# A change to a kernel

A Trainium2 kernel in raw Bass. Each change is traced through the code before it is run; then its result is given, and at the end why.

## The inputs

From the reference program:

~~~python
kernel_name = 'mk_vit_tower_d4_tok_img768_r4_236d19'
~~~

The reference program's inputs, by name, type and shape:

~~~text
x: float32 [16, 3, 96, 96]
L0_tok_W: float32 [768, 192]
L0_tok_b: float32 [192]
L0_attn_w_qkv: float32 [576, 192]
L0_attn_b_qkv: float32 [576]
L0_attn_w_proj: float32 [192, 192]
L0_attn_b_proj: float32 [192]
L0_ffn_w_gate: float32 [192, 16]
L0_ffn_expert_bias: float32 [16]
L0_ffn_wg: float32 [16, 192, 384]
L0_ffn_wu: float32 [16, 192, 384]
L0_ffn_wd: float32 [16, 384, 192]
L0_ffn_swg: float32 [192, 384]
L0_ffn_swu: float32 [192, 384]
L0_ffn_swd: float32 [384, 192]
L1_attn_Wq: float32 [192, 192]
L1_attn_bq: float32 [192]
L1_attn_Wk: float32 [192, 192]
L1_attn_bk: float32 [192]
L1_attn_Wv: float32 [192, 192]
L1_attn_bv: float32 [192]
L1_ffn_wq: float32 [192, 192]
L1_ffn_bq: float32 [192]
L1_ffn_wk: float32 [192, 192]
L1_ffn_bk: float32 [192]
L1_ffn_wv: float32 [192, 192]
L1_ffn_bv: float32 [192]
L1_ffn_wo: float32 [192, 192]
L1_ffn_bo: float32 [192]
L1_ffn_ln1_g: float32 [192]
L1_ffn_ln1_b: float32 [192]
L1_ffn_ln2_g: float32 [192]
L1_ffn_ln2_b: float32 [192]
L1_ffn_fc1_w: float32 [768, 192]
L1_ffn_fc1_b: float32 [768]
L1_ffn_fc2_w: float32 [192, 768]
L1_ffn_fc2_b: float32 [192]
L1_ffn_r_ln_g: float32 [192]
L1_ffn_r_ln_b: float32 [192]
L1_ffn_r_in_w: float32 [128, 192]
L1_ffn_r_in_b: float32 [128]
L1_ffn_r_o1_w: float32 [128, 256]
L1_ffn_r_o1_b: float32 [128]
L1_ffn_r_o2_w: float32 [64, 128]
L1_ffn_r_o2_b: float32 [64]
L1_ffn_r_o3_w: float32 [4, 64]
L1_ffn_r_o3_b: float32 [4]
L1_ffn_lra_down: float32 [3, 64, 192]
L1_ffn_lra_up: float32 [3, 192, 64]
L2_attn_A: float32 [192, 16]
L2_attn_W_delta: float32 [192, 192]
L2_attn_delta_bias: float32 [192]
L2_attn_W_B: float32 [3072, 192]
L2_attn_W_C: float32 [3072, 192]
L2_ffn_Wg: float32 [128, 192]
L2_ffn_e_bias: float32 [128]
L2_ffn_W_gate_up: float32 [128, 192, 928]
L2_ffn_W_down: float32 [128, 464, 192]
L2_ffn_Wsg: float32 [192, 928]
L2_ffn_Wsu: float32 [192, 928]
L2_ffn_Wsd: float32 [928, 192]
L3_attn_W_qkv: float32 [192, 576]
L3_attn_b_qkv: float32 [576]
L3_attn_W_proj: float32 [192, 192]
L3_attn_b_proj: float32 [192]
L3_ffn_gate_w: float32 [192, 16]
L3_ffn_gate_b: float32 [16]
L3_ffn_fc1_w: float32 [16, 192, 384]
L3_ffn_fc1_b: float32 [16, 384]
L3_ffn_ln_w: float32 [16, 384]
L3_ffn_ln_b: float32 [16, 384]
L3_ffn_fc2_w: float32 [16, 384, 192]
L3_ffn_fc2_b: float32 [16, 192]
~~~

## The kernel

This version passes the check below. Parts that the changes do not touch are left out, as marked.

~~~python
from contextlib import ExitStack
import numpy as np
import concourse.bass as bass
from concourse import mybir
F32 = mybir.dt.float32
F32R = mybir.dt.float32r
U32 = mybir.dt.uint32
BF16 = mybir.dt.bfloat16
ALU = mybir.AluOpType
ACT = mybir.ActivationFunctionType
AX = mybir.AxisListType
IMAGES, SEQ, DIM = 16, 36, 192
TOKENS = IMAGES * SEQ
Q = 96
HALF = TOKENS // 2
# ... lines 16 to 18 left out
TILE = 96
TILES = TOKENS // TILE
HEADS, HEAD_DIM = 12, 16
# ... lines 22 to 26 left out
BRIDGE = 2
STEP = 4
ZEROS = 6
SETS = 2
EPS = 1e-5
R = 128
# ... lines 33 to 39 stand in the diff
    _m["groups"] = -(-_steps // (SETS * _m["group"]))
    _m["blocks"] = STEP * (SETS * _m["group"] * _m["groups"] + 1)
MAX_BLOCKS = max(_m["blocks"] for _m in MOE.values())
SPARE = 8 * TILE * (TILES + 1)
GROUPS = {
    "const": [("ident", 128, 128), ("ones", 128, 128), ("mean192", 128, 256), ("before", 128, 128), ("upto", 128, 128),
# ... lines 46 to 56 left out
            ("rin", 128, 2 * 128), ("rinb", 128, 1), ("ro1", 128, 2 * 128), ("ro1b", 128, 1),
            ("ro2", 128, 64), ("ro2b", 64, 1), ("ro3", 64, 4), ("ro3b", 128, 4),
            ("ldown", 128, 2 * DIM), ("lup01", 128, 256), ("lup2", 64, 256)],
# ... lines 60 to 66 stand in the diff
    def __init__(self, nc, ctx, dram):
        self.nc, self.dram, self.of_layer = nc, dram, []
        self.h, self.xn = (ctx.enter_context(nc.sbuf_tensor(x, [128, 2, TOKENS], F32)) for x in ("h", "xn"))
        self.psum = ctx.enter_context(nc.psum_tensor("bank", [128, 8 * 512], F32))
        self.bank = [self.psum[:, 512 * i:512 * i + 512] for i in range(8)]
        self.loaded = {g: ctx.enter_context(nc.semaphore(f"loaded_{g}")) for g in GROUPS}
# ... lines 73 to 76 left out
        self.p, self.full, self.packed = {}, {}, {}
# ... lines 78 to 86 left out
        self.rows_bf = {k: ctx.enter_context(nc.sbuf_tensor(f"rows_bf{k}", [128, R, k], BF16))
                        for k in (2, 4, 6)}
        self.iota_bf = ctx.enter_context(nc.sbuf_tensor("iota_bf", [128, MAX_BLOCKS], BF16))
        self.x_rows = {k: nc.dram_tensor(f"x_rows_{k}", [TILE * (TILES + 1), 256 + m["experts"]], F32, kind="Internal").ap()
                       for k, m in MOE.items()}
        self.y_rows = {k: nc.dram_tensor(f"y_rows_{k}", [SPARE + R * m["blocks"], DIM], F32, kind="Internal").ap()
                       for k, m in MOE.items()}
        self.shifts = nc.dram_tensor("shifts", [16, DIM], F32, kind="Internal").ap()
        self.fc2_b = ctx.enter_context(nc.sbuf_tensor("fc2_b", [16, DIM], F32))
        self.shared_in = {k: ctx.enter_context(nc.semaphore(f"shared_in_{k}")) for k in ("L0", "L2")}
# ... lines 97 to 101 left out
    def sem(self, name):
        s = self.nc.alloc_semaphore(name)
        self.of_layer.append(s)
        return s
    def load_table(self, func):
        at = self.table_loads
        self.table_loads += 1
        self.nc.scalar.activation(self.unread[:, at:at + 1], self.p["ones"][:, 0:1], func)
# ... lines 110 to 113 left out
def cols(ap, n):
    return ap.rearrange("p (n m) -> p n m", n=n)
def spread(ap, axis, n):
    a = ap.unsqueeze(axis)
    shape = list(a.shape)
    shape[axis] = n
    return a.broadcast_to(shape)
def half_of(u):
    return slice(64 * (u % 2), 64 * (u % 2) + 64)
# ... lines 123 to 126 left out
        mm = pe.matmul(out[half_of(u), :], by_feature[:, 128:DIM], moving, start=True, stop=True)
# ... lines 128 to 130 left out
    def link(ins):
        count[0] += 1
        ins.then_inc(sem, 1)
        eng.wait_ge(sem, count[0])
    return link
def load_all(T):
    nc = T.nc
    with ExitStack() as ctx:
# ... lines 139 to 145 left out
        def _(sp):
# ... lines 147 to 155 left out
            rows = T.y_rows["L2"][8 * TILE:SPARE, :].rearrange("(i p k) d -> p i k d", p=TILE, k=8)
# ... lines 157 to 163 left out
            dve.tensor_copy(T.ones_bf[:, :], T.p["ones"])
            dve.tensor_copy(T.before_bf[:, :], T.p["before"])
# ... lines 166 to 179 left out
        def _(act):
            for u in range(4):
                m, s = u // 2, HALF * (u % 2)
                act.wait_ge(products, u + 1)
                act.activation(T.h[:, m, s:s + HALF], T.bank[u][:, 0:HALF], ACT.Identity,
                               bias=T.p["tokb"][:, m:m + 1])
def wake(T, bank, n):
    for _ in range(n):
        T.nc.tensor.matmul(bank[:, :], T.p["ones"], T.packed["const"][:, 0:512], start=True, stop=True)
def layer_norm(T, name, x, out, meanwhile=None, on_pool=None, affine=(), func=None, again=None):
    nc = T.nc
    HT, mean = TILES // 2, cols(T.p["mean192"], 2)
    with ExitStack() as ctx:
        xc = ctx.enter_context(nc.sbuf_tensor(f"{name}_xc", [128, 2, TOKENS], F32))
        sq = ctx.enter_context(nc.sbuf_tensor(f"{name}_sq", [128, 2, TOKENS], F32))
        sd = ctx.enter_context(nc.sbuf_tensor(f"{name}_sd", [TILE, TILES], F32))
        inv = ctx.enter_context(nc.sbuf_tensor(f"{name}_inv", [TILE, TILES], F32))
# ... lines 197 to 205 left out
        centred = T.sem(f"{name}_centred")
        squared = T.sem(f"{name}_squared")
        variances = T.sem(f"{name}_variances")
        deviations = T.sem(f"{name}_deviations")
        inverted = T.sem(f"{name}_inverted")
# ... lines 211 to 311 left out
def linear(T, name, outs, terms, lhsT, rhs, by_act=None, by_dve=None, size=Q, after=None, on_pool=None, planes=False, bridge=0):
# ... lines 313 to 370 left out
def values_by_token(T, name, x, w, v, group, bias=None, clear=None):
# ... lines 372 to 407 left out
def wide_attention(T, name, qk, v, softmax_scale, linear_scale, take, size=Q):
    nc = T.nc
    per = PAIRS // 2
    with ExitStack() as ctx:
        sm = ctx.enter_context(nc.sbuf_tensor(f"{name}_sm", [PAIR, PAIRS, PAIR], F32))
        probs_t = ctx.enter_context(nc.sbuf_tensor(f"{name}_pt", [PAIR, PAIRS, PAIR], F32))
        mx = ctx.enter_context(nc.sbuf_tensor(f"{name}_mx", [PAIR, PAIRS], F32))
        total = ctx.enter_context(nc.sbuf_tensor(f"{name}_total", [PAIR, PAIRS], F32))
        sem = lambda what: T.sem(f"{name}_{what}")
# ... lines 417 to 489 left out
def head_attention(T, name, qk, wide, v, vb, att, sparse, also=None):
# ... lines 491 to 497 left out
        def sb(what, shape, dt=F32):
            return ctx.enter_context(nc.sbuf_tensor(f"{name}_{what}", shape, dt))
        sem = lambda what: T.sem(f"{name}_{what}")
# ... lines 501 to 671 left out
    RING = 9
    def __init__(self, T, ctx):
        nc, self.T, self.E, self.C = T.nc, T, MOE["L3"]["experts"], MOE["L3"]["chunks"]
        self.I = MOE["L3"]["width"]
        self.w = [ctx.enter_context(nc.sbuf_tensor(f"sw_w{j}", [128, self.C * DIM], F32)) for j in range(self.RING)]
        self.cols = [ctx.enter_context(nc.sbuf_tensor(f"sw_cols{j}", [128, self.C * 48], F32)) for j in range(self.RING)]
        self.shift = ctx.enter_context(nc.sbuf_tensor("sw_shift", [64, DIM], F32))
        self.loaded = [T.sem(f"sw_loaded{j}") for j in range(self.RING)]
        self.summed, self.shift_in, self.stored = (T.sem(f"sw_{x}") for x in ("summed", "shift_in", "stored"))
    def load(self, sp, first, end):
        for e in range(first, end):
            j = e % self.RING
            if e >= self.RING:
                sp.wait_ge(self.summed, e - self.RING + 1)
            sp.dma_start(self.w[j][:, :], self.T.dram["L3w2"][e, :, 0:self.C * DIM]).then_inc(self.loaded[j], 16)
            sp.dma_start(self.cols[j][:, :], self.T.dram["L3cols"][e, :, :]).then_inc(self.loaded[j], 16)
# ... lines 688 to 704 left out
        dve.tensor_tensor(self.T.fc2_b[:, :], self.T.p["L3b2"], bank[0:16, 0:DIM], ALU.add)
def head_projections(T, name, x, w, wv, qk, qkb, v, wide, router=None, extra=None):
    nc = T.nc
    VU, RING = IMAGES // 2, 4
    ring = T.bank[2:6]
    with ExitStack() as ctx:
        sem = lambda what: T.sem(f"{name}_{what}")
# ... lines 712 to 831 left out
    def __init__(self, T, ctx, y, yr, xa, bits):
        sb = lambda what, shape: ctx.enter_context(T.nc.sbuf_tensor(f"b1_{what}", shape, F32))
        self.T, self.y, self.yr, self.xa, self.bits = T, y, yr, xa, bits
        self.e, self.gb, self.h1 = (sb(x, [128, TOKENS]) for x in ("e", "gb", "h1"))
        self.h2, self.g, self.lg = sb("h2", [64, TOKENS]), sb("g", [128, IMAGES]), sb("lg", [128, 2, TOKENS])
        (self.xa_in, self.e_made, self.e_in, self.g_in, self.gb_in, self.h1_made, self.h1_in, self.h2_made, self.h2_in,
         self.logits_made, self.lg_in, self.chosen) = map(
            lambda x: T.sem(f"b1_{x}"), ("xa_in", "e_made", "e_in", "g_in", "gb_in", "h1_made", "h1_in", "h2_made", "h2_in",
                                         "logits_made", "lg_in", "chosen"))
        self.logit_bank = T.bank[0], T.bank[1], T.bank[6], T.bank[7]
# ... lines 842 to 897 left out
        for i, bank in enumerate(self.logit_bank):
# ... lines 899 to 919 left out
def biased(T, out, bias, func=ACT.Identity):
# ... lines 921 to 936 left out
        w2 = cols(p["l0proj"], 2)
# ... lines 938 to 950 left out
def layer1_block(T):
    nc, p = T.nc, T.p
    with ExitStack() as outer:
# ... lines 954 to 956 left out
        bits = outer.enter_context(nc.sbuf_tensor("b1_bits", [128, 2, TOKENS], F32))
        sel = outer.enter_context(nc.sbuf_tensor("b1_sel", [128, 2, TOKENS], F32))
        inv = outer.enter_context(nc.sbuf_tensor("b1_inv", [128, 2, TOKENS], F32))
        xa = outer.enter_context(nc.sbuf_tensor("b1_xa", [128, 2, TOKENS], F32))
        with ExitStack() as ctx:
            def sb(what, shape):
                return ctx.enter_context(nc.sbuf_tensor(f"b1_{what}", shape, F32))
# ... lines 964 to 981 left out
            def sb(what, shape):
                return ctx.enter_context(nc.sbuf_tensor(f"b1_{what}", shape, F32))
# ... lines 984 to 1003 left out
            def sb(what, shape):
                return ctx.enter_context(nc.sbuf_tensor(f"b1_{what}", shape, F32))
# ... lines 1006 to 1026 left out
        def sb(what, shape, dt=F32):
            return ctx.enter_context(nc.sbuf_tensor(f"ssm_{what}", shape, dt))
        sem = lambda what: T.sem(f"ssm_{what}")
# ... lines 1030 to 1041 left out
        loaded = [sem(f"loaded{i}") for i in range(NW)]
# ... lines 1043 to 1195 left out
class Experts:
    def __init__(self, T, key, ctx):
        nc, m = T.nc, MOE[key]
        self.T, self.key, self.ctx = T, key, ctx
        self.E, self.K, self.B, self.C = m["experts"], m["pairs"], m["blocks"], m["chunks"]
        self.I, self.group, self.groups = m["width"], m["group"], m["groups"]
# ... lines 1202 to 1207 left out
        self.rows_in = [self.sb(f"rows_in{s}", [R, STEP], U32) for s in range(SETS)]
        self.norm = self.sb("norm", [TILE, TILES])
        self.w1 = [self.sb(f"w1_{j}", [128, self.W1]) for j in range(STEP)]
        self.w2 = [self.sb(f"w2_{j}", [128, self.W2]) for j in range(STEP)]
        self.shift = [self.sb(f"shift{j}", [128, DIM]) for j in range(STEP if key == "L3" else 0)]
        self.xr = [self.sb(f"xr{j}", [R, 256 + self.E]) for j in range(SETS * STEP)]
        self.loaded = [T.sem(f"{key}_loaded{j}") for j in range(SETS * STEP)]
        self.gathered = [T.sem(f"{key}_gathered{j}") for j in range(SETS * STEP)]
        self.idx_in = T.sem(f"{key}_idx_in")
    def sb(self, what, shape, dt=F32):
        return self.ctx.enter_context(self.T.nc.sbuf_tensor(f"{self.key}_{what}", shape, dt))
    def load(self, sp, b, j):
        e = sp.value_load(self.plan[0:1, bass.ds(b, 1)], min_val=0, max_val=self.E - 1)
        sp.dma_start(self.w1[j][:, :], self.w1_d[bass.ds(e, 1), :, :].rearrange("e p n -> (e p) n")).then_inc(self.loaded[j], 16)
        sp.dma_start(self.w2[j][:, :], self.w2_d[bass.ds(e, 1), :, :].rearrange("e p n -> (e p) n")).then_inc(self.loaded[j], 16)
        if self.shift:
            sp.dma_start(self.shift[j][:, :], self.T.shifts[bass.ds(e, 1), :].broadcast_to([128, DIM])).then_inc(self.loaded[j], 16)
    def gather(self, pool, j):
        at = self.rows_in[j // STEP][:, j % STEP:j % STEP + 1]
        pool.indirect_dma_start(self.xr[j][:, :], None, self.x_rows[:, :], bass.IndirectOffsetOnAxis(ap=at, axis=0))\
            .then_inc(self.gathered[j], 16)
class Shared:
    HID, RING = 6, 4
    def __init__(self, T, key, ctx):
        nc, m = T.nc, MOE[key]
        sb = lambda what, shape: ctx.enter_context(nc.sbuf_tensor(f"{key}_{what}", shape, F32))
        self.T, self.C = T, m["chunks"] * (2 if key == "L2" else 1)
        self.N = m["width"] // m["chunks"]
        if key == "L0":
            self.s1 = sb("s1", [128, T.dram["L0s1"].shape[1]])[:, :]
            self.s2 = sb("s2", [128, T.dram["L0s2"].shape[1]])[:, :]
        else:
            self.s1, self.s2 = T.shared_L2
        self.w1, self.w2 = cols(self.s1, 2), cols(self.s2[0:self.N, 0:self.C * 256], self.C)
        self.weights_in = T.shared_in[key]
        self.hid, self.up = sb("s_hid", [self.N, self.HID, HALF]), sb("s_up", [self.N, self.C, HALF])
        self.made, self.out, self.hidden, self.down, self.in_h = (T.sem(f"{key}_s_{x}") for x in ("made", "out", "hidden", "down", "in_h"))
    def first(self, pe, s, bank, start, end):
        for f in range(start // 2, end // 2):
            for c in range(2):
                for part in range(2):
# ... lines 1249 to 1252 left out
                    lanes = half_of(u) if c else slice(0, 128)
# ... lines 1254 to 1264 left out
    def take(self, act, s, bank):
        if s:
            act.wait_ge(self.down, 2)
        for u in range(2 * self.C):
# ... lines 1269 to 1271 left out
            if u % 2 == 0:
                if v >= self.HID:
                    act.wait_ge(self.hidden, v - self.HID + 1)
                act.activation(self.hid[:, v % self.HID, :], got, ACT.Silu).then_inc(self.out, 1)
            else:
                act.copy(self.up[:, u // 2, :], got).then_inc(self.out, 1)
    def products(self, eng, s, start, end):
        for f in range(start, end):
            v = self.C * s + f
            eng.wait_ge(self.out, 2 * v + 2)
            eng.tensor_tensor(self.up[:, f, :], self.hid[:, v % self.HID, :], self.up[:, f, :], ALU.mult).then_inc(self.hidden, 1)
    def add(self, dve, s, bank):
        for mo in range(2):
            at = slice(HALF * s, HALF * s + HALF)
# ... lines 1286 to 1291 stand in the diff
        T, key = X.T, X.key
        self.X, self.T, self.K = X, T, X.K
        sb = lambda what, shape: ctx.enter_context(T.nc.sbuf_tensor(f"{key}_{what}", shape, F32))
        self.got = space[0:TILE, 0:TILES * X.K * DIM].rearrange("p (i k d) -> p i k d", i=TILES, k=X.K)
        self.acc = sb("acc", [TILE, TILES, DIM]) if key == "L0" else cols(T.packed["L1a"][0:TILE, 0:TILES * DIM], TILES)
        self.summed_y = cols(T.packed["tok"][0:TILE, 0:TILES * DIM], TILES)
        self.all_stored = T.sem(f"{key}_all_stored")
        self.fetched = [T.sem(f"{key}_fetched{i}") for i in range(2)]
        self.added, self.scaled, self.turned, self.step = (T.sem(f"{key}_{x}") for x in ("added", "y_scaled", "y_turned", "sum_step"))
        self.h_turned, self.out_made, self.out_stored = (T.sem(f"{key}_{x}") for x in ("h_turned", "out_made", "out_stored"))
    def sp(self, sp):
        rows = self.X.y_rows[8 * TILE:SPARE, :].rearrange("(i p k) d -> p i k d", p=TILE, k=8)
        sp.wait_ge(self.all_stored, 1)
        for half in range(2):
            at = slice(TILES // 2 * half, TILES // 2 * half + TILES // 2)
            sp.dma_start(self.got[:, at, :, :], rows[:, at, 0:self.K, :]).then_inc(self.fetched[half], 16)
        if not self.X.shared:
            out = self.T.dram["out"].rearrange("(i p) d -> p i d", p=TILE)
            for half in range(2):
                at = slice(TILES // 2 * half, TILES // 2 * half + TILES // 2)
                sp.wait_ge(self.out_made, TILES // 2 * (half + 1))
                sp.dma_start(out[:, at, :], self.summed_y[:, at, :]).then_inc(self.out_stored, 16)
            sp.wait_ge(self.out_stored, 32)
    def dve(self, dve):
        T, K, got, acc, HT = self.T, self.K, self.got, self.acc, TILES // 2
# ... lines 1317 to 1339 stand in the diff
        self.X.shared.add(dve, 1, 4)
        dve.wait_ge(self.X.shared.in_h, 4)
        for half in range(2):
            for c in range(2):
                at = slice(HALF * half, HALF * half + HALF)
                dve.wait_ge(self.turned, 2 * half + c + 1)
# ... lines 1346 to 1353 left out
    def pe(self, pe):
        T, HT = self.T, TILES // 2
# ... lines 1356 to 1367 left out
        for half in range(2):
            for c in range(2):
                for j in range(HT):
                    pe.wait_ge(self.scaled, HT * half + j + 1)
                    mm = into_plane(pe, c, T.bank[2 * half + c][:, TILE * j:TILE * j + TILE], self.summed_y[:, HT * half + j, :],
                                    T.p["ident"][0:TILE, 0:TILE])
                mm.then_inc(self.turned, 1)
        wake(T, T.bank[7], BRIDGE)
def experts(T, key):
# ... lines 1377 to 1387 stand in the diff
def route(X):
    T, key = X.T, X.key
    nc, p = T.nc, T.p
# ... lines 1391 to 1396 stand in the diff
        sem = lambda what: T.sem(f"{key}_{what}")
        xrow = sb("xrow", [TILE, TILES, 256 + E])
        value = xrow[:, :, 256:256 + E]
        choice, marked, left = (sb(x, [TILE, TILES, E]) for x in ("choice", "marked", "left"))
        best = sb("best", [TILE, TILES, 8])
        mask = sb("mask", [TILE, TILES, E], BF16)
        keep = sb("keep", [TILE, TILES, E]) if CAP < TOKENS else mask
        slot, slot8 = sb("slot", [TILE, TILES, E]), sb("slot8", [TILE, TILES, 8])
        slot_u, pos_u = sb("slot_u", [TILE, TILES, 8], U32), sb("pos_u", [TILE, TILES, 8], U32)
# ... lines 1406 to 1412 stand in the diff
        picked = sb("picked", [TILE, TILES, E])
        stat = sb("stat", [TILE, TILES])
        if not shared:
            b2_of = sb("b2_of", [E, TOKENS])
        (logits_made, x_turned, xt_in, valued, chosen, lowered, masked, counted, located, kept, blocks_known, ends_made,
         started, compared, planned, plan_known, paired, pairs_used, indexed, table_known, x_stored, step,
         b2_made, picks, picks_turned, picks_in) = map(
            sem, ("logits_made", "x_turned", "xt_in", "valued", "chosen", "lowered", "masked", "counted", "located", "kept",
# ... lines 1421 to 1433 left out
        def _(pe):
# ... lines 1435 to 1466 left out
            for g in range(2):
                at = T.bank[g][0:TILE, 0:HT * E]
                pe.matmul(at, T.before_bf[0:TILE, 0:TILE], mask[:, HT * g:HT * g + HT, :], start=True, stop=False)
                for i in range(HT * g + HT - 1):
                    first = max(i + 1, HT * g) - HT * g
# ... lines 1472 to 1489 left out
            pe.matmul(T.bank[2][0:1, 8:8 + B], p["ones"][0:E, 0:1], past[:, :], start=True, stop=True).then_inc(planned, 1)
            if shared:
# ... lines 1492 to 1498 stand in the diff
                    mm = pe.matmul(T.bank[3][0:R, 0:B], at_row[i % 2][:, :, k], at_block[i % 2][:, k, :],
                                   start=(i == 0 and k == 0), stop=(i == TILES - 1 and k == K - 1))
# ... lines 1501 to 1522 stand in the diff
                for g in range(2):
                    act.wait_ge(logits_made, g + 1)
                    act.activation(value[:, HT * g:HT * g + HT, :], cols(T.bank[g][0:TILE, 0:HT * E], HT), ACT.Sigmoid)\
                        .then_inc(valued, 1)
            for u in range(TILES // 2):
                act.wait_ge(x_turned, u + 1)
# ... lines 1529 to 1543 stand in the diff
                shared.products(pool, 0, 0, shared.C - late)
            pool.wait_ge(table_known, 1)
            pool.tensor_copy(X.rows_in[0][:, :], X.idx[:, 0:STEP, 0]).then_inc(X.idx_in, 1)
            pool.wait_ge(X.idx_in, 1)
            pool.wait_ge(x_stored, 16)
# ... lines 1549 to 1558 stand in the diff
                    dve.wait_ge(valued, g + 1)
                    ins = dve.tensor_tensor(choice[:, at, :], value[:, at, :], spread(gate_bias, 1, HT), ALU.add)
                else:
                    dve.wait_ge(logits_made, g + 1)
                    ins = dve.tensor_tensor(choice[:, at, :], cols(T.bank[g][0:TILE, 0:HT * E], HT), spread(gate_bias, 1, HT), ALU.add)
# ... lines 1564 to 1566 left out
            for i in range(TILES):
                ins = dve.max(best[:, i, :], choice[:, i, :])
            link(ins)
            if key != "L2":
                dve.tensor_tensor(marked[:, :, :], choice[:, :, :], best[:, :, 0:1].broadcast_to([TILE, TILES, E]), ALU.subtract)\
                    .then_inc(lowered, 1)
            top = MOE[key]["top"]
            link(dve.memset(best[:, :, top:8], 3.0e38))
# ... lines 1575 to 1592 stand in the diff
                                   ALU.is_gt))
            dve.tensor_reduce(nblk[:, :], over[:, :], AX.X, ALU.add).then_inc(blocks_known, 1)
            if CAP < TOKENS:
                for g in range(2):
                    at = slice(HT * g, HT * g + HT)
                    dve.wait_ge(located, g + 1)
                    dve.scalar_tensor_tensor(keep[:, at, :], cols(T.bank[g][0:TILE, 0:HT * E], HT), float(CAP), mask[:, at, :],
                                             ALU.is_lt, ALU.mult).then_inc(kept, 1)
# ... lines 1601 to 1605 left out
            for g in range(2):
                at = slice(HT * g, HT * g + HT)
                dve.wait_ge(started, g + 1)
                ins = dve.scalar_tensor_tensor(slot[:, at, :], cols(T.bank[g][0:TILE, 0:HT * E], HT), float(R), keep[:, at, :],
                                               ALU.add, ALU.mult)
                link(ins)
            for i in range(TILES):
                ins = dve.max(slot8[:, i, :], slot[:, i, :])
# ... lines 1614 to 1618 left out
            link(dve.tensor_copy(pos[:, :, :], pos_u[:, :, :]))
            link(dve.tensor_tensor(base[:, :, :], slot8[:, :, :], pos[:, :, :], ALU.subtract))
            vtok = cols(p["vtok"], TILES)
# ... lines 1622 to 1628 stand in the diff
                ins.then_inc(paired, 1)
            dve.wait_ge(pairs_used, TILES)
            got = T.bank[3][0:R, 0:B]
# ... lines 1632 to 1635 left out
            dve.scalar_tensor_tensor(X.idx[:, :, 0], tile[:, :], TILE / R, lane[:, :], ALU.mult, ALU.add).then_inc(table_known, 1)
            dve.wait_ge(table_known, 1)
# ... lines 1638 to 1644 left out
            if key != "L3":
                link(dve.tensor_tensor(picked[:, :, :], value[:, :, :], mask[:, :, :], ALU.mult))
                link(dve.tensor_reduce(stat[:, :], picked[:, :, :], AX.X, ALU.add))
                if key == "L2":
# ... lines 1649 to 1657 stand in the diff
                for u in range(4):
                    mo, s = u // 2, u % 2
                    at = slice(HALF * s, HALF * s + HALF)
                    dve.wait_ge(b2_made, u + 1)
                    dve.tensor_tensor(T.h[:, mo, at], T.h[:, mo, at], T.bank[4 + u][:, 0:HALF], ALU.add)
def run_blocks(X):
    T, key = X.T, X.key
    nc, p = T.nc, T.p
    B, I, C, N, E, group = X.B, X.I, X.C, X.N, X.E, X.group
    BUFS = SETS * STEP
    gate_bank, up_bank = (T.bank[0], T.bank[2]), (T.bank[1], T.bank[3])
    turn_bank, down_bank = (T.bank[4], T.bank[5]), (T.bank[6], T.bank[7])
    with ExitStack() as ctx:
        def sb(what, shape, n=STEP):
            return [ctx.enter_context(nc.sbuf_tensor(f"{key}_{what}{j}", shape, F32)) for j in range(n)]
        sem = lambda what: T.sem(f"{key}_{what}")
        more = sb("more", [128, STEP * (X.W1 + X.W2)], 1)[0]
        more1, more2 = cols(more[:, 0:STEP * X.W1], STEP), cols(more[:, STEP * X.W1:STEP * (X.W1 + X.W2)], STEP)
        w1, w2 = X.w1 + [more1[:, j, :] for j in range(STEP)], X.w2 + [more2[:, j, :] for j in range(STEP)]
        X.w1, X.w2 = w1, w2
        xr = X.xr
        xt, hid, act_out, y = sb("xtb", [128, 2, R]), sb("hid", [N, C, R]), sb("act", [N, C, R]), sb("yb", [R, DIM], BUFS)
        rows_out = [ctx.enter_context(nc.sbuf_tensor(f"{key}_rows_out{h}", [R, STEP], U32)) for h in range(SETS)]
        first = sb("first", [1, SETS], 1)[0]
        stored = [sem(f"stored{h}") for h in range(SETS)]
        turned, xt_in, gate, up, acted, hidden, down, y_in, out_known, noted = map(
# ... lines 1684 to 1750 left out
        def _(pe):
            pe.sem_inc(y_in, STEP)
            turn(pe, 0, 1, 0)
            def step(r, q, s):
                def upwards(j):
# ... lines 1756 to 1763 left out
                    for f in range(C):
                        at = 2 * I + N * f
                        for a, made in ((0, gate), (1, up)):
                            half = slice(64 * a, 64 * a + 64)
# ... lines 1768 to 1771 left out
                def downwards(j):
                    pe.wait_ge(hidden, q * STEP + j + 1)
                    pe.wait_ge(y_in, q * STEP + j + STEP - 1)
                    wd = cols(w2[s + j][0:N, 0:C * DIM], C)
                    for f in range(C):
                        mm = pe.matmul(down_bank[j % 2][0:R, 0:DIM], act_out[j][:, f, :], wd[:, f, :], start=(f == 0), stop=(f == C - 1))
                    mm.then_inc(down, 1)
# ... lines 1779 to 1826 left out
def run_normed_blocks(X):
    T, key = X.T, X.key
    nc, p = T.nc, T.p
    B, I, C, N, E, group = X.B, X.I, X.C, X.N, X.E, X.group
    BUFS = SETS * STEP
    up_bank, turn_bank, down_bank = (T.bank[0], T.bank[1]), (T.bank[2], T.bank[3]), T.bank[4:8]
    with ExitStack() as ctx:
        def sb(what, shape, n=STEP):
            return [ctx.enter_context(nc.sbuf_tensor(f"{key}_{what}{j}", shape, F32)) for j in range(n)]
        sem = lambda what: T.sem(f"{key}_{what}")
        more = sb("more", [128, STEP * (X.W1 + X.W2)], 1)[0]
        more1, more2 = cols(more[:, 0:STEP * X.W1], STEP), cols(more[:, STEP * X.W1:STEP * (X.W1 + X.W2)], STEP)
        w1, w2 = X.w1 + [more1[:, j, :] for j in range(STEP)], X.w2 + [more2[:, j, :] for j in range(STEP)]
        X.w1, X.w2 = w1, w2
        shift = X.shift = X.shift + sb("shiftb_", [128, DIM])
        xr = X.xr
        xt, hid, square, y = sb("xtb", [128, 2, R]), sb("hid", [N, C, R]), sb("square", [N, C, R]), sb("yb", [R, DIM], BUFS)
        centred = sb("centred", [N, C, DIM + 1])
        stat, gate_in = sb("stats", [R, 2, STEP], 1)[0], sb("gate_in", [R, STEP], 1)[0]
        sum_sq, lifted, var, inv, factor, power = (sb(x, [R, STEP], 1)[0]
                                                   for x in ("sum_sq", "lifted", "var", "inv", "factor", "power"))
        rows_out = [ctx.enter_context(nc.sbuf_tensor(f"{key}_rows_out{h}", [R, STEP], U32)) for h in range(SETS)]
        first = sb("first", [1, SETS], 1)[0]
# ... lines 1850 to 1898 left out
                def invert(pair):
                    two = slice(2 * pair, 2 * pair + 2)
                    pool.wait_ge(variances, q * 2 + pair + 1)
                    pool.sem_inc(noted, 1)
                    pool.tensor_tensor(inv[:, two], var[:, two], power[:, two], ALU.pow).then_inc(inverted, 1)
# ... lines 1904 to 1947 left out
                def downwards(j):
                    pe.wait_ge(y_in, q * STEP + j + 1)
                    pe.wait_ge(acted, q * STEP + j + 1)
                    pe.wait_ge(weights_made, q * STEP + j + 1)
                    for f in range(C):
                        pe.matmul(down_bank[j][0:R, 0:DIM + 1], hid[j][:, f, :], centred[j][:, f, :],
                                  start=(f == 0), stop=False)
                    pe.wait_ge(squares_made, q * STEP + j + 1)
                    for f in range(C):
                        mm = pe.matmul(down_bank[j][0:R, DIM + 1:DIM + 2], square[j][:, f, :], p["ones"][:, 0:1],
                                       start=False, stop=(f == C - 1))
                    mm.then_inc(down, 1)
# ... lines 1960 to 2010 left out
                def centre(j):
                    dve.wait_ge(X.loaded[s + j], r * 48 + 48)
                    dve.wait_ge(down, q * STEP + j + 1)
                    for f in range(C):
                        gain = C * DIM + f
                        ins = dve.scalar_tensor_tensor(centred[j][:, f, 0:DIM], w2[s + j][:, DIM * f:DIM * f + DIM],
                                                       w2[s + j][:, gain:gain + 1], shift[s + j][:, :], ALU.mult, ALU.subtract)
                    ins.then_inc(weights_made, 1)
# ... lines 2019 to 2021 left out
                def deviate(pair):
                    two, n = slice(2 * pair, 2 * pair + 2), 2 * q + pair
                    dve.wait_ge(stats_in, 2 * n + 2)
                    dve.tensor_tensor(sum_sq[:, two], stat[:, 0, two], stat[:, 0, two], ALU.mult).then_inc(square_sums, 1)
                    dve.tensor_scalar(lifted[:, two], stat[:, 1, two], 1.0 / I, EPS, ALU.mult, ALU.add).then_inc(lifted_made, 1)
                    dve.wait_ge(square_sums, n + 1)
                    dve.wait_ge(lifted_made, n + 1)
                    dve.scalar_tensor_tensor(var[:, two], sum_sq[:, two], -1.0 / (I * I), lifted[:, two], ALU.mult, ALU.add)\
                        .then_inc(variances, 1)
# ... lines 2031 to 2057 left out
        def sb(what, shape):
            return ctx.enter_context(nc.sbuf_tensor(f"a3_{what}", shape, F32))
# ... lines 2060 to 2122 left out
def planes(w):
    return np.concatenate([w[:128], np.concatenate([w[128:], w[128:]])], axis=1)
def plane_cols(w):
    return np.concatenate([w, w[:, 128:]], axis=1)
def plane_vec(*bs):
    return np.concatenate([planes(b[:, None]) for b in bs], axis=1)
def chunks(w, n):
# ... lines 2130 to 2157 left out
def layout(x):
    in_pairs = np.arange(DIM).reshape(2, 2, 3, HEAD_DIM).transpose(0, 2, 1, 3).reshape(-1)
    def rows(b, n):
        return np.broadcast_to(b.reshape(1, -1), (n, b.size))
# ... lines 2162 to 2181 left out
    j, k = np.arange(128), np.arange(128)[:, None]
    f.update(sD=planes(x["L2_attn_W_delta"].T[:, wide_and_rest]), sDb=x["L2_attn_delta_bias"][wide_and_rest].reshape(2, 128).T,
             sA=A[at_d, at_n].T,
# ... lines 2185 to 2191 stand in the diff
        at = 0
        for name, parts, n in items:
            t[0:parts, at:at + n] = f[name]
            at += n
    im = x["x"].reshape(IMAGES, 3, 6, 16, 6, 16).transpose(1, 3, 5, 0, 2, 4).reshape(PATCH_K, 128, TOKENS)
# ... lines 2197 to 2200 left out
    def first(w):
# ... lines 2202 to 2220 left out
    bias = np.zeros((16, 128 - Q, 2 * 384), np.float32)
# ... lines 2222 to 2231 left out
def kernel(**inputs):
# ... lines 2233 to 2236 left out
    dram = {k: nc.dram_tensor(f"in_{k}", a.shape, F32, kind="ExternalInput").ap() for k, a in arrays.items()}
    dram["out"] = nc.dram_tensor("out_h", (TOKENS, DIM), F32, kind="ExternalOutput").ap()
# ... lines 2239 to 2241 left out
~~~

## The check

Each version is built for the chip and then run in the instruction-level simulator with its race detector on. The run must end, and the outputs must be finite and agree with the reference within bounds. A version can fail by a data race, a semaphore race, a deadlock, NaN or inf, wrong values, a read of memory that it has not written, or a refusal by the build. The simulator fills memory that was never written with NaN and refuses most reads of bytes that still belong to an earlier tile.

## Change 1, to the kernel above

~~~diff
--- before.py
+++ after.py
@@ -33,7 +33,7 @@
 MOE = {
     "L0": dict(experts=16, top=2, pairs=2, cap=TOKENS, width=384, chunks=3, group=3, between=(2, 0, 2, 2), by_tile=(0,)),
     "L2": dict(experts=128, top=6, pairs=6, cap=192, width=464, chunks=4, group=4, between=(6, 0, 2, 2), by_tile=(0, 2)),
-    "L3": dict(experts=16, top=3, pairs=4, cap=TOKENS, width=384, chunks=3, group=5),
+    "L3": dict(experts=16, top=3, pairs=3, cap=TOKENS, width=384, chunks=3, group=4),
 }
 for _m in MOE.values():
     _steps = -(-((TOKENS * _m["pairs"] + _m["experts"] * (R - 1)) // R) // STEP)
@@ -60,7 +60,8 @@
     "L2a": [("sD", 128, 2 * 256), ("sDb", 128, 2), ("sA", 128, SCAN_TILES),
             ("restsum", 128, 128), ("L2gate", 128, 256), ("L2gateb", TILE, 128)],
     "L3a": [("aq", 128, 2 * 256), ("ak", 128, 2 * 256), ("av", 128, 2 * DIM), ("aqkb", 128, 4), ("avb", Q, 2), ("aproj", Q, 2 * 256), ("aprojb", 128, 2),
-            ("L3gate", 128, 32), ("L3gateb", TILE, 16), ("L3b2", 16, DIM)],
+            ("L3gate", 128, 32), ("L3gateb", TILE, 16), ("L3b2", 16, DIM),
+            ("c1", 128, 2 * 384), ("c1b", 128, 3)],
 }
 WIDTHS = {g: sum(n for _, _, n in items) for g, items in GROUPS.items()}
 class Tower:
@@ -1286,6 +1287,90 @@
             dve.wait_ge(self.down, 2 * s + mo + 1)
             dve.tensor_tensor(self.T.h[:, mo, at], self.T.h[:, mo, at], self.T.bank[bank + mo][:, 0:HALF], ALU.add)\
                 .then_inc(self.in_h, 1)
+class Common:
+    RING = 4
+    def __init__(self, T, ctx):
+        sb = lambda what, shape: ctx.enter_context(T.nc.sbuf_tensor(f"c_{what}", shape, F32))
+        self.T, self.C, self.I = T, MOE["L3"]["chunks"], MOE["L3"]["width"]
+        self.w1 = cols(T.full["c1"], 2)
+        self.w2, self.shift = sb("w2", [128, T.dram["L3w2"].shape[2]]), sb("shift", [128, DIM])
+        self.centred = sb("centred", [128, self.C, DIM + 1])
+        self.hid, self.square = sb("hid", [128, self.C, TOKENS]), sb("square", [128, self.C, TOKENS])
+        self.stat, self.rows = sb("stat", [TILE, TILES, 2]), sb("rows", [TILE, TILES, DIM])
+        self.sum_sq, self.lifted, self.var, self.inv, self.power = (sb(x, [TILE, TILES])
+                                                                    for x in ("sum_sq", "lifted", "var", "inv", "power"))
+        (self.loaded, self.ones_set, self.weights_made, self.made, self.acted, self.squared, self.down, self.stats_in, self.sums,
+         self.variances, self.power_set, self.inverted, self.rows_in) = map(
+            lambda x: T.sem(f"c_{x}"), ("loaded", "ones_set", "weights_made", "made", "acted", "squared", "down", "stats_in", "sums",
+                                        "variances", "power_set", "inverted", "rows_in"))
+    def half(self, s):
+        return slice(TILES // 2 * s, TILES // 2 * s + TILES // 2)
+    def load(self, sp):
+        sp.dma_start(self.w2[:, :], self.T.dram["L3w2"][0, :, :]).then_inc(self.loaded, 16)
+        sp.dma_start(self.shift[:, :], self.T.shifts[0:1, :].broadcast_to([128, DIM])).then_inc(self.loaded, 16)
+    def centre(self, dve):
+        dve.memset(self.centred[:, :, DIM:DIM + 1], 1.0).then_inc(self.ones_set, 1)
+        dve.wait_ge(self.loaded, 32)
+        for f in range(self.C):
+            gain = self.C * DIM + f
+            ins = dve.scalar_tensor_tensor(self.centred[:, f, 0:DIM], self.w2[:, DIM * f:DIM * f + DIM], self.w2[:, gain:gain + 1],
+                                           self.shift[:, :], ALU.mult, ALU.subtract)
+        ins.then_inc(self.weights_made, 1)
+    def up(self, pe, first):
+        for c in range(2):
+            for u in (first, first + 1):
+                s, f = u // self.C, u % self.C
+                if c == 0 and u >= self.RING:
+                    pe.wait_ge(self.acted, u - self.RING + 1)
+                lanes = half_of(u) if c else slice(0, 128)
+                mm = pe.matmul(self.T.bank[4 + u % self.RING][:, 0:HALF], self.w1[lanes, c, 128 * f:128 * f + 128],
+                               self.T.xn[lanes, c, HALF * s:HALF * s + HALF], start=(c == 0), stop=(c == 1))
+                if c:
+                    mm.then_inc(self.made, 1)
+    def gelus(self, act):
+        for u in range(2 * self.C):
+            s, f = u // self.C, u % self.C
+            hid, square = (x[:, f, HALF * s:HALF * s + HALF] for x in (self.hid, self.square))
+            act.wait_ge(self.made, u + 1)
+            act.activation(hid, self.T.bank[4 + u % self.RING][:, 0:HALF], ACT.Gelu, bias=self.T.p["c1b"][:, f:f + 1])\
+                .then_inc(self.acted, 1)
+            act.wait_ge(self.acted, u + 1)
+            act.activation(square, hid, ACT.Square).then_inc(self.squared, 1)
+    def out(self, i):
+        s, j = i // (TILES // 2), i % (TILES // 2)
+        return self.T.bank[2 * s + j // 2][0:TILE, (DIM + 2) * (j % 2):(DIM + 2) * (j % 2) + DIM + 2]
+    def downwards(self, pe, i):
+        pe.wait_ge(self.weights_made, 1)
+        pe.wait_ge(self.acted, self.C * (i // (TILES // 2) + 1))
+        at = slice(TILE * i, TILE * i + TILE)
+        for f in range(self.C):
+            pe.matmul(self.out(i)[:, 0:DIM + 1], self.hid[:, f, at], self.centred[:, f, :], start=(f == 0), stop=False)
+        pe.wait_ge(self.squared, self.C * (i // (TILES // 2) + 1))
+        for f in range(self.C):
+            mm = pe.matmul(self.out(i)[:, DIM + 1:DIM + 2], self.square[:, f, at], self.T.p["ones"][:, 0:1],
+                           start=False, stop=(f == self.C - 1))
+        mm.then_inc(self.down, 1)
+    def deviate(self, dve, s):
+        at = self.half(s)
+        dve.wait_ge(self.down, TILES // 2 * (s + 1))
+        for i in range(at.start, at.stop):
+            ins = dve.tensor_copy(self.stat[:, i, :], self.out(i)[:, DIM:DIM + 2])
+        ins.then_inc(self.stats_in, 1)
+        dve.wait_ge(self.stats_in, s + 1)
+        dve.tensor_tensor(self.sum_sq[:, at], self.stat[:, at, 0], self.stat[:, at, 0], ALU.mult).then_inc(self.sums, 1)
+        dve.tensor_scalar(self.lifted[:, at], self.stat[:, at, 1], 1.0 / self.I, EPS, ALU.mult, ALU.add).then_inc(self.sums, 1)
+        dve.wait_ge(self.sums, 2 * s + 2)
+        dve.scalar_tensor_tensor(self.var[:, at], self.sum_sq[:, at], -1.0 / (self.I * self.I), self.lifted[:, at], ALU.mult, ALU.add)\
+            .then_inc(self.variances, 1)
+    def invert(self, pool, s):
+        at = self.half(s)
+        pool.wait_ge(self.power_set, 1)
+        pool.wait_ge(self.variances, s + 1)
+        pool.tensor_tensor(self.inv[:, at], self.var[:, at], self.power[:, at], ALU.pow).then_inc(self.inverted, 1)
+    def keep_rows(self, act, s):
+        act.wait_ge(self.inverted, s + 1)
+        for i in range(self.half(s).start, self.half(s).stop):
+            act.activation(self.rows[:, i, :], self.out(i)[:, 0:DIM], ACT.Copy, scale=self.inv[:, i:i + 1]).then_inc(self.rows_in, 1)
 class Tail:
     OUT_BANK = 0, 1, 3
     def __init__(self, X, ctx, space):
@@ -1317,23 +1402,28 @@
         link = chained(dve, self.step)
         if self.X.shared:
             self.X.shared.products(dve, 1, 0, self.X.shared.C)
+        else:
+            rows = self.X.common.rows
+            for u in range(TILES // 2):
+                two = slice(2 * u, 2 * u + 2)
+                dve.wait_ge(self.h_turned, u + 1)
+                ins = dve.tensor_tensor(rows[:, two, :], rows[:, two, :], cols(T.bank[self.OUT_BANK[u]][0:TILE, 0:2 * DIM], 2), ALU.add)
+            link(ins)
         for half in range(2):
             at = slice(HT * half, HT * half + HT)
             dve.wait_ge(self.fetched[half], 16)
-            if K > 2:
+            if K == 6:
                 n = K // 2
                 link(dve.tensor_tensor(got[:, at, 0:n, :], got[:, at, 0:n, :], got[:, at, n:K, :], ALU.add))
             ins = dve.tensor_tensor(acc[:, at, :], got[:, at, 0, :], got[:, at, 1, :], ALU.add)
-            if K == 6:
+            if K > 2:
                 link(ins)
                 ins = dve.tensor_tensor(acc[:, at, :], acc[:, at, :], got[:, at, 2, :], ALU.add)
             ins.then_inc(self.added, 1)
             if not self.X.shared:
                 dve.wait_ge(self.added, half + 1)
                 for i in range(HT * half, HT * half + HT):
-                    dve.wait_ge(self.h_turned, i // 2 + 1)
-                    h_rows = T.bank[self.OUT_BANK[i // 2]][0:TILE, DIM * (i % 2):DIM * (i % 2) + DIM]
-                    dve.scalar_tensor_tensor(self.summed_y[:, i, :], acc[:, i, :], self.X.norm[:, i:i + 1], h_rows, ALU.mult, ALU.add)\
+                    dve.scalar_tensor_tensor(self.summed_y[:, i, :], acc[:, i, :], self.X.norm[:, i:i + 1], rows[:, i, :], ALU.mult, ALU.add)\
                         .then_inc(self.out_made, 1)
         if not self.X.shared:
             return
@@ -1377,11 +1467,14 @@
     with ExitStack() as ctx:
         X = Experts(T, key, ctx)
         X.shared = shared = None if key == "L3" else Shared(T, key, ctx)
+        X.common = Common(T, ctx) if key == "L3" else None
         def meanwhile(sp):
             if key == "L0":
                 sp.dma_start(shared.s1, T.dram["L0s1"]).then_inc(T.shared_in[key], 16)
                 sp.dma_start(shared.s2, T.dram["L0s2"]).then_inc(T.shared_in[key], 16)
             sp.wait_ge(T.loaded[f"{key}a"], 16)
+            if X.common:
+                X.common.load(sp)
         layer_norm(T, f"{key}f_ln", T.h, T.xn, meanwhile, func=ACT.Sigmoid if key == "L2" else ACT.Exp)
         route(X)
         (run_normed_blocks if key == "L3" else run_blocks)(X)
@@ -1391,6 +1484,7 @@
     E, K, B, CAP = X.E, X.K, X.B, MOE[key]["cap"]
     HT, shared = TILES // 2, X.shared
     late = 1 if key == "L2" else 0
+    common, KP = X.common, K + K % 2
     with ExitStack() as ctx:
         def sb(what, shape, dt=F32):
             return ctx.enter_context(nc.sbuf_tensor(f"{key}_{what}", shape, dt))
@@ -1406,7 +1500,7 @@
         pos, base = sb("pos", [TILE, TILES, 8], BF16), sb("base", [TILE, TILES, 8])
         over, nblk, ends = sb("over", [E, 5]), sb("nblk", [E, 1]), sb("ends", [E, 1])
         past = sb("past", [E, B])
-        at_row = [sb(f"at_row{i}", [TILE, R, K], BF16) for i in range(2)]
+        at_row = [sb(f"at_row{i}", [TILE, R, KP], BF16) for i in range(2)]
         at_block = [sb(f"at_block{i}", [TILE, K, B], BF16) for i in range(2)]
         code, spare, y_row = sb("code", [R, B]), sb("spare", [R, B]), sb("y_row", [R, B])
         lane, tile, pair = (sb(x, [R, B], U32) for x in ("lane", "tile", "pair"))
@@ -1492,7 +1586,6 @@
                 shared_units(between[3])
             else:
                 pe.wait_ge(xt_in, TILES // 2)
-                wake(T, T.bank[7], BRIDGE // 2)
             for i in range(TILES):
                 pe.wait_ge(paired, i + 1)
                 for k in range(K):
@@ -1501,22 +1594,29 @@
                 mm.then_inc(pairs_used, 1)
                 if shared:
                     shared_units(by_tile[i % len(by_tile)])
-                else:
-                    wake(T, T.bank[7], BRIDGE // 2)
+                elif i < common.C:
+                    common.up(pe, 2 * i)
+                elif i == TILES - 1:
+                    common.downwards(pe, 0)
             if shared:
                 shared_units(2 * shared.C)
                 shared.second(pe, 0, 4)
             else:
+                common.downwards(pe, 1)
+                common.downwards(pe, 2)
                 pe.wait_ge(picks, 1)
+                pe.wait_ge(common.acted, 2 * common.C)
                 for i in range(TILES):
                     mm = pe.transpose(T.bank[4 + i // HT][0:E, TILE * (i % HT):TILE * (i % HT) + TILE], picked[:, i, :],
                                       p["ident"][0:TILE, 0:TILE])
                 mm.then_inc(picks_turned, 1)
+                pe.wait_ge(table_known, 1)
+                for i in range(TILES // 2, TILES):
+                    common.downwards(pe, i)
                 pe.wait_ge(picks_in, 2)
                 for u in range(4):
                     mo, s = u // 2, u % 2
                     into_plane(pe, mo, T.bank[4 + u][:, 0:HALF], T.fc2_b, b2_of[:, HALF * s:HALF * s + HALF]).then_inc(b2_made, 1)
-                wake(T, T.bank[3], BRIDGE)
         @block.scalar
         def _(act):
             if key == "L2":
@@ -1529,15 +1629,17 @@
                 act.copy(xrow[:, 2 * u:2 * u + 2, 0:256], cols(T.bank[5 + u][0:TILE, :], 2)).then_inc(xt_in, 1)
             if key != "L2":
                 act.wait_ge(lowered, 1)
-                first = 1 if key == "L3" else 0
-                act.activation(value[:, :, first:E], marked[:, :, first:E], ACT.Exp).then_inc(valued, 1)
+                act.activation(value[:, :, :], marked[:, :, :], ACT.Exp).then_inc(valued, 1)
             if shared:
                 shared.take(act, 0, 4)
             else:
+                T.load_table(ACT.Gelu)
+                common.gelus(act)
                 act.wait_ge(picks_turned, 1)
                 for s in range(2):
                     act.copy(b2_of[:, HALF * s:HALF * s + HALF], T.bank[4 + s][0:E, 0:HALF]).then_inc(picks_in, 1)
-                T.load_table(ACT.Gelu)
+                for s in range(2):
+                    common.keep_rows(act, s)
         @block.gpsimd
         def _(pool):
             if shared:
@@ -1549,10 +1651,16 @@
             pool.wait_ge(T.zeroed, 16 * (len(MOE) + TILES))
             for j in range(STEP):
                 X.gather(pool, j)
+            if common:
+                pool.memset(common.power[:, :], -0.5).then_inc(common.power_set, 1)
+                for s in range(2):
+                    common.invert(pool, s)
         @block.vector
         def _(dve):
             link = chained(dve, step)
             gate_bias = p[f"{key}gateb"]
+            if common:
+                common.centre(dve)
             for g in range(2):
                 at = slice(HT * g, HT * g + HT)
                 if key == "L2":
@@ -1575,18 +1683,10 @@
             for i in range(TILES):
                 ins = dve.match_replace(left[:, i, :], best[:, i, :], choice[:, i, :], -3.0e38)
             link(ins)
-            ins = dve.tensor_tensor(mask[:, :, :], left[:, :, :], choice[:, :, :], ALU.not_equal)
-            if key == "L3":
-                link(ins)
-                ins = dve.memset(mask[:, :, 0:1], 1.0)
-            ins.then_inc(masked, 1)
+            dve.tensor_tensor(mask[:, :, :], left[:, :, :], choice[:, :, :], ALU.not_equal).then_inc(masked, 1)
             dve.wait_ge(masked, 1)
             if key != "L2":
                 dve.wait_ge(valued, 1)
-            if key == "L3":
-                link(dve.tensor_reduce(stat[:, :], value[:, :, 1:E], AX.X, ALU.add))
-                dve.tensor_copy(value[:, :, 0], stat[:, :]).then_inc(valued, 1)
-            elif key == "L0":
                 dve.sem_inc(valued, 1)
             dve.wait_ge(counted, 1)
             link(dve.tensor_tensor(over[:, :], T.bank[2][0:E, 0:1].broadcast_to([E, 5]), p[f"levels{'_cap' if CAP < TOKENS else ''}"][0:E, :],
@@ -1622,7 +1722,7 @@
             for i in range(TILES):
                 if i >= 2:
                     dve.wait_ge(pairs_used, i - 1)
-                dve.tensor_tensor(at_row[i % 2][:, :, :], T.rows_bf[K][0:TILE, :, :], spread(pos[:, i, 0:K], 1, R), ALU.is_equal)
+                dve.tensor_tensor(at_row[i % 2][:, :, :], T.rows_bf[KP][0:TILE, :, :], spread(pos[:, i, 0:KP], 1, R), ALU.is_equal)
                 for k in range(K):
                     ins = dve.tensor_scalar(at_block[i % 2][:, k, :], T.iota_bf[0:TILE, 0:B], base[:, i, k:k + 1],
                                             vtok[:, i, k:k + 1], ALU.is_equal, ALU.mult)
@@ -1649,9 +1749,13 @@
                     link(dve.tensor_scalar(stat[:, :], stat[:, :], 1e-20, 0.4, ALU.add, ALU.mult))
                 dve.reciprocal(X.norm[:, :], stat[:, :])
             else:
+                link(dve.tensor_reduce(stat[:, :], value[:, :, :], AX.X, ALU.add))
                 link(dve.reciprocal(X.norm[:, :], stat[:, :]))
                 link(dve.tensor_tensor(picked[:, :, :], value[:, :, :], mask[:, :, :], ALU.mult))
-                dve.tensor_tensor(picked[:, :, :], picked[:, :, :], spread(X.norm[:, :], 2, E), ALU.mult).then_inc(picks, 1)
+                link(dve.tensor_tensor(picked[:, :, :], picked[:, :, :], spread(X.norm[:, :], 2, E), ALU.mult))
+                dve.memset(picked[:, :, 0:1], 1.0).then_inc(picks, 1)
+                for s in range(2):
+                    common.deviate(dve, s)
             if shared:
                 shared.add(dve, 0, 4)
             else:
@@ -2185,7 +2289,8 @@
              restsum=k % 64 == j % 64, L2gate=planes(x["L2_ffn_Wg"].T), L2gateb=rows(x["L2_ffn_e_bias"], TILE),
              aq=planes(by_threes(aw[:, 0])), ak=planes(by_threes(aw[:, 1])), av=planes(aw[:, 2][:, in_pairs]),
              aqkb=by_threes(ab[:2]).reshape(4, 128).T, avb=vec(ab[2][in_pairs]), aproj=fm(plane_cols(x["L3_attn_W_proj"][in_pairs])),
-             aprojb=plane_vec(x["L3_attn_b_proj"]), L3gate=planes(x["L3_ffn_gate_w"]), L3gateb=rows(x["L3_ffn_gate_b"], TILE), L3b2=x["L3_ffn_fc2_b"])
+             aprojb=plane_vec(x["L3_attn_b_proj"]), L3gate=planes(x["L3_ffn_gate_w"]), L3gateb=rows(x["L3_ffn_gate_b"], TILE), L3b2=x["L3_ffn_fc2_b"],
+             c1=planes(x["L3_ffn_fc1_w"][0]), c1b=x["L3_ffn_fc1_b"][0].reshape(3, 128).T)
     out = {}
     for g, items in GROUPS.items():
         t = out[g] = np.zeros((128, WIDTHS[g]), np.float32)
~~~

### Trace

1. Hunks in order.
   - `MOE["L3"]`: pairs 4 to 3, group 5 to 4.
   - `GROUPS["L3a"]`: adds `c1` (768 columns) and `c1b` (3).
   - New class `Common`: 13 semaphores, about 24 KiB per partition, banks 0–3 (`out`) and 4–7 (`up`).
   - `Tail.dve`: adds `h_turned` into `rows`, and a K=3 sum.
   - `experts`: builds `X.common` and loads it in `meanwhile`.
   - `route`: `KP`, `at_row` width, three wakes removed; PE, ACT, Pool and DVE call `Common`; the `mask`/`value` treatment of expert 0 is dropped; `picked[:, :, 0:1]` is set to 1.
   - `layout`: packs `c1`, `c1b`.

2. Block counts. 576·3 + 16·127 = 3760, //128 = 29, and 29/4 rounds up to 8 steps. `groups` = ceil(8/8) = 1 and `blocks` = 4·(2·4·1+1) = 36. The 32 working blocks cover the worst case of 29. Dropping expert 0 only lowers that, and 576 tokens on one expert need 5 blocks, the width of `over`.

3. K odd. `KP` = 4 and `rows_bf` has keys (2, 4, 6). `at_row` is `[TILE, R, 4]`, compared with `pos[:, i, 0:4]`; `pos` has 8 columns, so column 3 is written by the full-width copy. PE reads k = 0..2 only. For L0 and L2, `KP` equals K. The shapes match.

4. Does expert 0 leave the routing cleanly? Before, `mask[:, :, 0:1]` was forced to 1 on top of a top-3 with pairs=4, and the normaliser summed columns 1..15. Now column 0 enters the Exp and the sum. This needs the gate to push expert 0 far down. The old code already took `best` over all 16 columns and supplied expert 0 separately, which fits a masked column 0. The gate's preparation is among left-out lines, so this is an inference. With it, exp gives 0, the sum is unchanged, and `picked` column 0 is 1 as before (sum × 1/sum).

5. `valued`. ACT raises it to 1, DVE waits 1 and then runs `dve.sem_inc(valued, 1)`, giving 2 as the removed `tensor_copy` did. `value` is no longer written by DVE, so the removed write takes its hazard with it. `masked` now rides on the `not_equal` instruction itself.

6. `up`, trips i = 0, 1, 2: u = 0,1 to banks 4,5; u = 2,3 to 6,7; u = 4,5 to 4,5 again, after `acted` ≥ 1 and ≥ 2. Banks 5–7 held the x transposes; `pe.wait_ge(xt_in, TILES // 2)` stays before the loop. The c=1 row halves of two units run against different banks, so the row-tile collision in the Trainium skill's PSUM page does not apply. Per bank, start is at c=0 and stop at c=1.

7. `gelus`: waits `made` u+1, writes `hid`, waits `acted` u+1, then squares. `made` follows the c=1 matmul, and c=0 to the same bank completes earlier because matmuls complete in program order. No cycle: `up(4)` needs gelu 0, which needs only `up(0)`.

8. `downwards`. Can the stat column be wiped? i=0 writes bank 0 columns 0..192 with start, then column 193 with start=False. The first start cleared the bank's bits on three quadrants, so f=0 overwrites column 193 and f=1,2 add. i=1 starts in the same bank at 194; as the PSUM page states, only bits are cleared, and tile 0's group has ended. Width 388 is under 512.

9. Are banks 0 and 1 free at i = TILES-1? Their last shown DVE read is `slot`, closed by `link(ins)` before any `paired`; PE has waited `paired` 6. Banks 2 and 3: PE first passes `picks`, issued after the table work on DVE, and `table_known`. ACT's printed code in `route` has no read of bank 2 ahead of `keep_rows`. That covers the `got` read and any plan copy earlier in DVE's order.

10. `centred` column 192: the memset raises `ones_set`, which nobody waits on. PE waits `weights_made`, raised by the last of three later DVE instructions. Is the memset ordered? VectorE's queue is strict FIFO per the Trainium skill's PSUM page, and a held start is not the argument: the three writers fill other columns, and the increment belongs to the last. The passing `centre(j)` likewise increments only on the last of three writes. The column is complete when the count arrives.

11. Inputs of `centre`: two DMAs on `loaded`, and the wait is for the full 32. `shifts` in DRAM is written by an earlier stage whose `stored` wait is among left-out lines; that cannot be settled here. `c1` comes with `loaded["L3a"]`, waited in `meanwhile` before route.

12. Banks 4,5 for `picked`: `pe.wait_ge(common.acted, 2 * common.C)` is 6, so all gelu reads are over. ACT copies after `picks_turned`, and b2 matmuls wait `picks_in` 2. DVE adds those banks after `b2_made`.

13. Statistics. `deviate(0)` waits `down` 3, copies columns 192..193, then `stats_in` 1, `sums` 2, `variances` 1; `deviate(1)` uses 6, 2, 4, 2. Pool waits `power_set` and `variances`, all operands in SBUF. ACT `keep_rows(0)` reads banks 0,1 while PE writes 2,3 and DVE reads 2,3. `keep_rows(1)` follows `inverted` 2, after DVE has left those banks. No collision.

14. Cycle over the tail of route: PE's tiles 3..5 need `picks_in` from nobody; ACT copies need `picks_turned`, issued before them; DVE `deviate(1)` needs `down` 6; the b2 adds need `b2_made`, which needs `picks_in`, and ACT does those copies ahead of `keep_rows`. Pool reaches `invert` after `table_known` and `x_stored`, which need none of these results. It terminates.

15. `Tail`. `rows` is written by ACT in route, and `rows_in` is not waited on. Is that a race? `T.h` is likewise last added to in route with no increment and read later by other engines, so the block end has to carry the order; the block's printed headers agree, though its exit is library behaviour. The adds over u = 0,1,2 read banks 0,1,3 after `h_turned` 1,2,3, and `link(ins)` precedes `summed_y`. K=3: acc = got0+got1, linked, then + got2. K=6 keeps its fold plus got2; K=2 takes neither.

16. Arithmetic: out·inv with centred = gain·w2 − shift, var = sumsq/384 + eps − sum²/384², power −0.5. This is the formula in the printed parts of `run_normed_blocks`, with weight 1. `load_table(ACT.Gelu)` is moved, not added.

17. Space: `Common` is about 24 KiB and lives only in L3, whose expert weights are narrower than L2's. `L3a` grows by 3084 bytes. The total cannot be formed from the printed lines.

18. Weighing. No printed line yields a fault. The riskiest new access is PE's write of banks 2 and 3 in `downwards(3..5)`, closed by `pe.wait_ge(picks, 1)` together with `pe.wait_ge(table_known, 1)`. What remains open is the masked gate column, the ordering of `shifts`, and space. The forecast is that it passes.

Verdict before the run: it passes the check (chance of passing: 72 in 100).

### Result

The version passed the check. It also gave the right result on a Trainium2 chip.

## Why change 1 passed

A near version failed with a data race:

~~~text
PsumBankConflict: PSUM bank conflict (core 0): DVE READ(bank) and the earlier PE WRITE(bank) both use PSUM bank 1, partitions 0-31, and nothing orders them: the earlier instruction is PE instruction #3191 and engine DVE is only synchronized with PE instructions through #3179.
Prior Instruction I-8374 :  PE Matmult out=[dt.float32@bank_set+899:[[4096, 96], [1, 1]]] in=[dt.float32@par_const_set+128:[[1593, 128], [1, 1]], dt.float32@c_square_set+1440:[[1728, 128], [1, 96]]] start_tensor_calc=False stop_tensor_calc=True tile_size=(128, 128) tile_position=(0, 0)  update:S[c_down]++1
[cut]
~~~

From that version to this one:

~~~diff
--- before.py
+++ after.py
@@ -1338,5 +1338,6 @@
             act.activation(square, hid, ACT.Square).then_inc(self.squared, 1)
     def out(self, i):
-        return self.T.bank[i // 2][0:TILE, (DIM + 2) * (i % 2):(DIM + 2) * (i % 2) + DIM + 2]
+        s, j = i // (TILES // 2), i % (TILES // 2)
+        return self.T.bank[2 * s + j // 2][0:TILE, (DIM + 2) * (j % 2):(DIM + 2) * (j % 2) + DIM + 2]
     def downwards(self, pe, i):
         pe.wait_ge(self.weights_made, 1)
@@ -1610,4 +1611,5 @@
                                       p["ident"][0:TILE, 0:TILE])
                 mm.then_inc(picks_turned, 1)
+                pe.wait_ge(table_known, 1)
                 for i in range(TILES // 2, TILES):
                     common.downwards(pe, i)
~~~

The place most likely to break was DVE's `deviate(0)`, which reads the first three tiles' statistics while PE computes the last three. `deviate(0)` waits only for `down` 3, and nothing makes PE wait for that read before `downwards` of tiles 3 to 5.

The near version used `bank[i // 2]`, which put tiles 2 and 3 both in bank 1. Its message names PE output element 899 = 512 + 387, and 387 = 194 + 193 is the square-sum column of an odd tile. The input offset 1440 = 2·576 + 288 is f=2 of tile 3. The DVE READ is not printed in full, but the only printed DVE read of bank 1 that waits for tile 2's matmuls and not for tile 3's is tile 2's copy in `deviate(0)`.

The rule is in the message and the Trainium skill's PSUM page: two engines may not touch one bank and quadrant unordered, even in different columns.

Now `2 * s + j // 2` puts tiles 0–2 in banks 0 and 1 and tiles 3–5 in banks 2 and 3. Bank 3 held the index table, so the second hunk adds `pe.wait_ge(table_known, 1)`. PE's earlier `pe.wait_ge(picks, 1)` already implies it, because DVE raises `picks` after `table_known`. The new mapping without the added wait: not run.

The trace in hindsight. The forecast was right. Step 13 decided it: ACT on banks 0 and 1 while PE writes and DVE reads 2 and 3. It did not spell out `deviate(0)` against tiles 3 to 5, though its bank split covers that pair; step 18 named the related reuse of banks 2 and 3. Steps 4, 11 and 17 rested on left-out lines, and step 15 on the block end ordering `rows`. The pass, with the right result on the chip, settles these for this build and these inputs: space, the `shifts` order, the gate column and `rows`.

To carry over. When a PSUM result is processed in halves, with one engine reading the first while PE fills the second, check that no bank holds tiles of both halves, and that any bank newly taken has had its earlier readers waited for.
